# A change to a kernel

A Trainium2 kernel in raw Bass. Each change is traced through the code before it is run; then its result is given, and at the end why.

## The inputs

From the reference program:

~~~python
kernel_name = 'mk_gnn_resnorm_d2_gnn_r8_989f23'
~~~

The reference program's inputs, by name, type and shape:

~~~text
x: float32 [12500, 64]
src: int32 [400000]
dst: int32 [400000]
edge_attr_64: float32 [400000, 64]
L0_gnn_W1_l: float32 [64, 64]
L0_gnn_b1_l: float32 [64]
L0_gnn_W1_r: float32 [64, 64]
L0_gnn_W2_l: float32 [64, 64]
L0_gnn_b2_l: float32 [64]
L0_gnn_W2_r: float32 [64, 64]
L1_gnn_Wq: float32 [64, 64]
L1_gnn_bq: float32 [64]
L1_gnn_Wk: float32 [64, 64]
L1_gnn_bk: float32 [64]
L1_gnn_We: float32 [64, 64]
L1_gnn_be: float32 [64]
L1_gnn_Wv: float32 [64, 64]
L1_gnn_bv: float32 [64]
~~~

## The kernel

This version passes the check below. Parts that the changes do not touch are left out, as marked.

~~~python
from contextlib import ExitStack
import numpy as np
import concourse.bass as bass
from concourse import mybir
F32 = mybir.dt.float32
BF16 = mybir.dt.bfloat16
F16 = mybir.dt.float16
I32 = mybir.dt.int32
ALU = mybir.AluOpType
ACT = mybir.ActivationFunctionType
AX = mybir.AxisListType.X
ENG = mybir.EngineType
P = 128
D = 64
HEADS = 4
HD = D // HEADS
K = 5
SLOTS = 5
# ... lines 19 to 21 left out
CH = 7
SUBS = 5
EE_A, EE_B = 3, 2
AHEAD = 2
SUM_SLOTS = SLOTS - 1
BEHIND = 2
# ... lines 28 to 34 stand in the diff
EPS = 1e-5
def program(nc, x, edges, dst, W1l, b1, W1r, W2l, b2, W2r, Wq, bq, Wk, bk, We, be, Wv, bv, edge_attr, out):
    N = x.shape[0]
    E = dst.shape[0]
    NB = -(-N // P)
    FULL = N // P
    REST = N - FULL * P
    GE = P * K
    G = E // GE
    TURNS = G // SLOTS
    BIG = TURNS // SUBS
    RING = SUBS * SLOTS
    CHUNKS = NB // CH
    WIDE = TURNS // 15 * 15
    ZEROED = NB // (BIG - 1)
    GC = TURNS
    GS = G - GC
    SUM_RING = SUBS * SUM_SLOTS
# ... lines 53 to 63 left out
    with ExitStack() as ctx:
# ... lines 65 to 68 left out
        def sem(name):
            return ctx.enter_context(nc.semaphore(name))
        node_x1 = sb("node_x1", [P, NB, 2 * D + 1], F32)
        node_x = node_x1[:, :, 0:2 * D]
        node_h = sb("node_h", [P, NB, 2 * D], F32)
# ... lines 74 to 78 left out
        kv = sb("kv", [P, SLOTS, K, 2 * D], F32)
# ... lines 80 to 83 left out
        at = EE_A * 2 * PAIRS * D
# ... lines 85 to 96 left out
        kqe = attention_space[:, K * P // 2:].rearrange("p (k f) -> p k f", k=K)
        attrT = sb("attrT", [P, PAIRS, P], F32)
        score = sb("score", [P, K * HEADS], F32)
        clipped = sb("clipped", [P, K * HEADS], F32)
        message = sb("message", [P, SLOTS, K, D], F32)
        def as_hots(tile, first, count=K):
# ... lines 103 to 111 left out
        def spare(count, dt=F32):
            spare_at[0] += count
            assert spare_at[0] <= SLOTS * K * D
            part = late[:, spare_at[0] - count:spare_at[0]]
# ... lines 116 to 121 left out
        rows = spare(D + 1)
        at = EE_A * 2 * PAIRS * D + tiles_a * K * D + NB * ROWS
# ... lines 124 to 127 left out
        assert at + P <= NB * ROW // 2 and kv_at + (SUBS - 1) * P <= SLOTS * K * 2 * D and SUBS == K
        after_h = node_h[:].rearrange("p b f -> p (b f)")
        hot32 = after_h[:, 0:SLOTS * K * P].rearrange("p (u k n) -> p u k n", u=SLOTS, k=K)
        at = SLOTS * K * P
        hot32_x = after_h[:, at:at + K * P].rearrange("p (k n) -> p k n", k=K)
        at += K * P
        hotT_x = after_h[:, at:at + K * P // 2].bitcast(BF16).rearrange("p (k n) -> p k n", k=K)
        at += K * P // 2
        q_block_x = after_h[:, at:at + ROW // 2].bitcast(BF16)
        at += ROW // 2
        edge_ids = after_h[:, at:at + SLOTS * K * P].bitcast(I32).rearrange("p (u e) -> p u e", u=SLOTS)
        at += SLOTS * K * P
        hotT = after_h[:, at:at + SLOTS * K * P // 2].bitcast(BF16).rearrange("p (u k e) -> p u k e", u=SLOTS, k=K)
        at += SLOTS * K * P // 2
# ... lines 142 to 148 stand in the diff
        mid = between[:, CH * 4 * D:CH * 5 * D].rearrange("p (i f) -> p i f", i=CH)
        assert 2 * D == P and CH * 5 * D <= K * NB * W // 2
        total = sb("total", [P, 2, CH], F32)
        raw_queries = message[:].rearrange("p u k d -> p (u k d)")[:, 0:3 * CH * D].rearrange("p (a i f) -> p a i f", a=3, i=CH)
        assert 3 * CH <= SLOTS * K
# ... lines 154 to 161 left out
        assert 10 * D <= CH * 2 * D
# ... lines 163 to 180 left out
        at = 3 * (G + 1)
        irow = later[:, at:at + 4 * G].bitcast(I32).rearrange("p (m g) -> p m g", m=4)
        at += 4 * G
        before = later[:, at:at + G + 1].bitcast(I32)
# ... lines 185 to 195 left out
        table = sb("table", [1, G + QUERIES + 8], I32)
# ... lines 197 to 205 left out
        ps_query = (ps_q, ps_kv[:, 512:1024], ps_e, ps_kv[:, 0:512], ps_sum)
        ps_node = [bank[:, K * D:(K + 1) * D] for bank in ps_query]
        assert len(ps_query) == SLOTS and QUERIES + 1 < SLOTS
        ps_main = [bank[:, half * (D + 1):(half + 1) * (D + 1)] for bank in (ps_sum, ps_q) for half in range(2)]
        ps_extra = ps_hot32[:, 0:D]
# ... lines 211 to 213 left out
        at = 2 * (D + 1)
# ... lines 215 to 220 left out
        weight = ps_t[:, 0:K * HEADS]
        kq = ps_t[:, 64:64 + K * D].rearrange("p (k f) -> p k f", k=K)
# ... lines 223 to 225 left out
        assert sum(count for _, count, _ in kvq_parts) == CH
# ... lines 227 to 233 left out
        for c in range(-1, CHUNKS + 1):
            two_order += [("normed", c - 1, half) for half in range(2) if 0 <= c - 1]
            two_order += [("rows", c + 1, half) for half in range(2) if c + 1 < CHUNKS]
        def two_use(kind, c, half):
            at = two_order.index((kind, c, half))
# ... lines 239 to 244 stand in the diff
        wT = sem("wT")
        w_ready = sem("w_ready")
        setup = sem("setup")
        span_ready = sem("span_ready")
# ... lines 249 to 259 left out
        def hold(engine):
            engine.nop(nofuse=True)
        class Pass:
            def __init__(self, name):
# ... lines 264 to 266 left out
                self.step = sem(f"{name}_step")
                self.added = sem(f"{name}_added")
                if name != "att":
                    self.x_hot, self.x_summed, self.x_added = (sem(f"{name}_x_{n}") for n in ("hot", "summed", "added"))
                    self.pair_hot, self.counted, self.copied = (sem(f"{name}_{n}") for n in ("pair_hot", "counted", "copied"))
                    self.rows, self.row_hot, self.row_summed = (sem(f"{name}_{n}") for n in ("rows", "row_hot", "row_summed"))
                    self.o_got, self.o_hot, self.o_summed, self.o_added, self.o_step = (
                        sem(f"{name}_o_{n}") for n in ("got", "hot", "summed", "added", "step"))
# ... lines 275 to 281 stand in the diff
                    self.scored = sem("att_scored")
                    self.clipped = sem("att_clipped")
                    self.weight = sem("att_weight")
                    self.message = sem("att_message")
        class Stage:
            def __init__(self, name, layer=False, table=False, norm=False):
# ... lines 288 to 290 left out
                if table:
# ... lines 292 to 298 left out
        class Extra:
            def __init__(self):
                self.apart, self.hot_c = sem("x_apart"), sem("x_hot_c")
                self.query = sem("x_query")
                self.hot32, self.summed, self.added = sem("x_hot32"), sem("x_summed"), sem("x_added")
        sum_x, sum_h, att, extra = Pass("sx"), Pass("sh"), Pass("att"), Extra()
# ... lines 305 to 315 left out
        def counted_words(engine, turn, n):
            _, words = nc.values_load_multi_w_load_instructions(
                counted_table[0:1, bass.ds(turn + SUBS, n)],
                engines=[engine], min_val=0, max_val=2**31 - 1,
                skip_runtime_bounds_check_because="any word is one of the table's, which are not negative")
            return [((w >> 15) & 127, (w >> 8) & 127, (w >> 1) & 127, w & 1) for w in words]
        def sum_words(engine, turn, ahead, n):
            _, words = nc.values_load_multi_w_load_instructions(
                sum_table[0:1, bass.ds(turn * SUM_SLOTS + (BEHIND + 1 - ahead), n)],
                engines=[engine], min_val=0, max_val=2**31 - 1,
                skip_runtime_bounds_check_because="any word is one of the table's, which are not negative")
            return [(w & 65535, (w >> 16) & 127, w >> 23) for w in words]
        def group_words(engine, turn, ahead, n):
            _, words = nc.values_load_multi_w_load_instructions(
                table[0:1, bass.ds(turn * SLOTS + (QUERIES + 1 - ahead), n)],
# ... lines 331 to 336 stand in the diff
                tiles_at.setdefault(2 * s + (2 if k < 2 else 3), []).append((s, k))
        copied_at = {2 * s + 4: s for s in range(SUBS)}
        turned_at = {EE_A: (0, 1, 2), EE_B: (0, 2)}
        made_at = {EE_A: (1, 2, 3), EE_B: (2, 3)}
# ... lines 341 to 344 left out
        def block_at(b):
            return nc.s_assert_within(
                b, 0, NB - 1, skip_runtime_bounds_check_because="blocks come from destinations below N, by the table")
        def over_features(a):
            return a.rearrange("p (i o) -> p i o", o=1).to_broadcast([P, CH, D])
        @block.sync
        def _(sp):
# ... lines 352 to 361 left out
            for i, b in enumerate((b1, b2)):
                sp.dma_start(bias[:, i, :], b.rearrange("(o d) -> o d", o=1).to_broadcast([P, D])).then_inc(w_landed, 16)
            def store_rows(d, view, tile, parts):
                with sp.Fori(0, CHUNKS) as c:
                    sp.wait_ge(d.ready, c * parts + parts)
                    sp.dma_start(view[:, bass.ds(c * CH, CH), :], tile[:, bass.ds(c * CH, CH), :]).then_inc(d.stored, 16)
            def load_sources(part, ring, landed, slots, first_group):
                sp.wait_ge(ids_in, 16 * landed)
                first, end = PARTS[part]
                sp.dma_start(src_ids[:, first * slots:end * slots, :],
                             edges_v[:, bass.ds(ring * (SUBS * slots) + (first_group + first * slots), (end - first) * slots), 0:K]).then_inc(ids_in, 16)
            def load_destinations(first, count):
                sp.dma_start(dst_ids[:, bass.ds(first * K, count * K)].rearrange("p (g k) -> p g k", g=count),
                             edges_v[:, bass.ds(first, count), K:2 * K]).then_inc(dst_in, 16)
            def load_edges(ring):
                load_destinations(ring * SUM_RING + GC, SUM_RING)
                load_destinations(ring * SUBS, SUBS)
                sp.dma_start(counted_src[:, bass.ds(ring * (SUBS * K), SUBS * K)].rearrange("p (g k) -> p g k", g=SUBS),
                             edges_v[:, bass.ds(ring * SUBS, SUBS), 0:K]).then_inc(dst_in, 16)
            def load_attr(e, per):
                sp.dma_start(attr[:, 0:per, 0:K * D], attr_v[:, bass.ds(e, per), :]).then_inc(attr_in, 16)
            def feed_sums(p, phase, first_e, per):
# ... lines 384 to 396 left out
                with sp.Fori(0, BIG - 2) as T:
                    if not phase:
# ... lines 399 to 402 left out
                if not phase:
                    sp.wait_ge(dst_in, 16 * 3 * BIG)
                    sp.dma_start(dst_ids[:, G * K:].rearrange("p (g k) -> p g k", g=AHEAD), edges_v[:, 0:AHEAD, K:2 * K]).then_inc(dst_in, 16)
                for T in (BIG - 2, BIG - 1):
                    for j in range(SUBS):
                        refill(j, T, (T + 1) % BIG, T + 1, T * SUBS + j + 1 < TURNS, not (phase and T == BIG - 1))
                if phase:
                    for part in range(len(PARTS)):
# ... lines 411 to 449 stand in the diff
            sp.wait_ge(be_stored, 16)
            for i in range(2 * PAIRS):
                sp.dma_start(be_parts[0:SPLIT, i, :], be_dram).then_inc(be_landed, 16)
            load_sources(1, 0, 1, SUM_SLOTS, GC)
# ... lines 454 to 457 left out
            feed_sums(sum_h, 1, EE_A * TURNS, EE_B)
            store_rows(d_kvq, kv_rows_v, node_h, len(kvq_parts))
            feed_attention(att)
            with sp.Fori(0, CHUNKS - 1) as c:
                sp.wait_ge(d_end.normed, c + 1)
                sp.dma_start(out_full[:, bass.ds(c * CH, CH), :], node_x[:, bass.ds(c * CH, CH), D:2 * D]).then_inc(d_end.stored, 16)
            sp.wait_ge(d_end.normed, CHUNKS)
            sp.dma_start(out_full[:, (CHUNKS - 1) * CH:FULL, :], node_x[:, (CHUNKS - 1) * CH:FULL, D:2 * D]).then_inc(d_end.stored, 16)
            sp.dma_start(out[FULL * P:N, :], node_x[0:REST, FULL, D:2 * D]).then_inc(d_end.stored, 16)
            sp.wait_ge(d_end.stored, 16 * (CHUNKS + 1))
        @block.gpsimd
        def _(pool):
# ... lines 470 to 483 left out
            def gather(p, through, phase, table_rows, into, width):
# ... lines 485 to 488 left out
                def beyond_windows(T, j):
                    skipped, _, _, some = counted_words(ENG.Pool, T * SUBS + j, 1)[0]
                    with pool.If(some):
                        pool.wait_ge(p.number, T * NUMBERS + NUMBERS)
                        pool.wait_ge(p.o_added, skipped * NB + 1)
                        hold(pool)
                        for k in range(K):
                            row_gather(into[:, SLOTS, k, 0:width], ring_src[:, j * K + k:j * K + k + 1], p.o_got)
                def ring(T, first_slots_free, slots):
                    for j in range(SUBS):
                        for part, (first, _) in enumerate(PARTS):
                            if j == first:
                                pool.wait_ge(ids_in, T * (16 * len(PARTS)) + 16 * (phase * BIG * len(PARTS) + part + 1))
                        for u in range(slots):
# ... lines 503 to 509 stand in the diff
                                if first_slots_free and at == min(beyond_at):
                                    pool.wait_ge(table_ready, 1)
                                beyond_windows(T, beyond_at[at])
                            for k in range(K):
                                row_gather(into[:, at % SLOTS, k, 0:width], src_ids[:, at, k:k + 1], p.got[at % SLOTS])
                if phase == 2:
                    with pool.Fori(0, BIG) as T:
                        ring(T, False, SLOTS)
                elif phase:
# ... lines 519 to 524 left out
            def scale(c, d):
                pool.wait_ge(d.rooted, c + 1)
                z = node_x[:, c * CH:(c + 1) * CH, D:2 * D]
                nc.gpsimd.tensor_tensor(z, z, over_features(std[:, c * CH:(c + 1) * CH]), ALU.mult).then_inc(d.normed, 1)
# ... lines 529 to 553 left out
        def _(pe):
# ... lines 555 to 559 left out
            for i in range(3):
                last = nc.tensor.transpose(ps_t[0:D, 512 + i * D:512 + (i + 1) * D], w_in[:, 4 + i, :], ident[0:D, 0:D])
            last.then_inc(wT, 1)
# ... lines 563 to 583 left out
            def sum_pairs(p, phase, first_e, per, nodes, width, rows_there, there):
# ... lines 585 to 611 left out
                def sum_beyond(T, s):
                    skipped, _, _, some = counted_words(ENG.PE, T * SUBS + s, 1)[0]
# ... lines 614 to 622 left out
                with pe.Fori(0, BIG) as T:
                    for j in range(SUBS):
                        t = T * SUBS + j
                        words = sum_words(ENG.PE, t, 0, SUM_SLOTS)
                        for u in range(SUM_SLOTS):
                            at = j * SUM_SLOTS + u
                            before, first, more = words[u]
# ... lines 630 to 660 left out
            def layer_one(d):
                def turn(c):
                    pe.wait_ge(d.meant, c + 1)
                    for half, (first, end, bank) in enumerate(one_banks[c % 2]):
                        if c >= 2:
                            pe.wait_ge(d.copied, 2 * (c - 2) + half + 1)
                        turn_blocks(node_x, c, first, end, bank, d.turned)
# ... lines 668 to 680 left out
            def layer_two(d, kvq):
                def turn(kind, c):
                    if kind == "rows":
                        pe.wait_ge(d.meant, c + 1)
                    else:
                        pe.wait_ge(d.normed, c + 1)
                    for half, (first, end) in enumerate(HALVES):
                        at, bank = two_use(kind, c, half)
                        if at >= 3:
                            pe.wait_ge(d.copied, at - 2)
                        if kind == "rows":
                            turn_blocks(node_h, c, first, end, bank, d.turned)
                        else:
                            turn_blocks(node_x, c, first, end, bank[0:D], d.turned, slice(D, 2 * D))
                def multiply(c):
                    pe.wait_ge(d.copied, two_use("rows", c, 1)[0] + 1)
# ... lines 697 to 713 left out
                for c in range(CHUNKS):
                    multiply(c)
                    if c > 0:
                        turn("normed", c - 1)
                    if c + 1 < CHUNKS:
                        turn("rows", c + 1)
                    if c > 0:
                        keys_values_queries(c - 1)
                turn("normed", CHUNKS - 1)
                keys_values_queries(CHUNKS - 1)
            def query_rows(to, turned, block_rows):
                for k in range(K):
                    for s in range(SPLIT):
                        mm = nc.tensor.matmul(to[:, k * D:(k + 1) * D], turned[:, k, :], block_rows[:, s * D:(s + 1) * D],
# ... lines 728 to 738 stand in the diff
                nc.tensor.matmul(ps_query[u][:, 0:1], ones16[:], zeros16[:, 0:1], start=False, stop=True).then_inc(p.query, 1)
            def sum_messages(to, one_hots, messages):
                for k in range(K):
# ... lines 742 to 755 stand in the diff
                        pe.wait_ge(p.message, g + SLOTS)
# ... lines 757 to 765 stand in the diff
                with pe.Fori(0, TURNS - 1) as t:
                    turn(t, False)
# ... lines 768 to 774 stand in the diff
            layer_one(d_one)
            sum_pairs(sum_h, 1, EE_A * TURNS, EE_B, node_h, D, d_one.ready, CHUNKS)
            layer_two(d_two, d_kvq)
            attend(att, extra)
        @block.scalar
        def _(act):
# ... lines 781 to 785 left out
            nc.scalar.dma_start(node_x[:, 0:FULL, D:2 * D], x_full).then_inc(x_in, 16)
            nc.scalar.dma_start(node_x[0:REST, FULL, D:2 * D], x_rest).then_inc(x_in, 16)
# ... lines 788 to 795 left out
            def square(c, d, into):
                act.wait_ge(d.centred, c + 1)
                nc.scalar.activation(into, node_x[:, c * CH:(c + 1) * CH, D:2 * D], ACT.Square).then_inc(d.squared, 1)
# ... lines 799 to 801 left out
            def layer_two(d, kvq):
# ... lines 803 to 810 left out
                def keys_and_values(c):
                    act.wait_ge(kvq.product, c + 1)
                    for first, count, part in kvq_parts:
                        nc.scalar.copy(node_h[:, c * CH + first:c * CH + first + count, :],
                                       part[:, 0:count * 3 * D].rearrange("p (i f) -> p i f", i=count)[:, :, 0:2 * D]).then_inc(kvq.ready, 1)
# ... lines 816 to 828 left out
            def edge_tiles(p, first_e, per, parts_before):
                def copy_counts(T, s):
                    if s == 0:
                        act.wait_ge(p.rows, T + 1)
# ... lines 833 to 844 left out
                with act.Fori(0, BIG) as T:
                    for part, (first, end) in enumerate(PARTS):
# ... lines 847 to 862 left out
                        nc.scalar.dma_start(ee_v[:, bass.ds(T * (SUBS * per) + (first_e + first * per), (end - first) * per), :],
                                            ee_out[part][:, 0:(end - first) * per, :]).then_inc(ee_stored, 16)
            edge_tiles(sum_x, 0, EE_A, 0)
            layer_one(d_one)
            edge_tiles(sum_h, EE_A * TURNS, EE_B, BIG * len(PARTS))
# ... lines 868 to 870 left out
            p, x = att, extra
            def block_edges(apart, into, ids, b, done, count, ready):
                nc.scalar.activation(apart, ids, ACT.Square, bias=opposite[:, bass.ds(b, 1)]).then_inc(done, 1)
                act.wait_ge(done, count)
# ... lines 875 to 889 stand in the diff
                        hold(act)
# ... lines 891 to 910 stand in the diff
            nc.scalar.activation(unused[:], zero[:], ACT.Sqrt)
            for c in range(CHUNKS):
                square(c, d_end, squares[:, c * CH:(c + 1) * CH, :])
                if c > 0:
# ... lines 915 to 917 left out
        def _(dve):
            v = nc.vector
            class Steps:
                def __init__(self, s, base=0):
                    self.s, self.base, self.n = s, base, 0
                def link(self, ins):
                    ins.then_inc(self.s, 1)
# ... lines 925 to 936 stand in the diff
                for _ in range(FREE):
                    v.engine_nop().then_inc(p.summed, 1)
                for _ in range(K):
                    v.engine_nop().then_inc(p.counted, 1)
                for one in (p.copied, p.rows, p.o_added):
                    v.engine_nop().then_inc(one, 1)
            for _ in range(SLOTS - 1):
                v.engine_nop().then_inc(att.message, 1)
            v.memset(node_x[:, FULL, :], 0.0).then_inc(consts, 1)
            v.memset(node_x[:, 0:FULL, 0:D], 0.0)
            v.memset(degree[:], 0.0)
            v.memset(node_x1[:, :, 2 * D:], 1.0)
# ... lines 949 to 983 left out
            v.engine_nop().then_inc(w_ready, 1)
# ... lines 985 to 1023 left out
            def one_hot(g, b, into):
                return v.scalar_tensor_tensor(into, dst_ids[:, bass.ds(g * K, K)].rearrange("p (k o) -> p k o", o=1).to_broadcast([P, K, P]),
                                              base[:, bass.ds(b, 1)], columns.rearrange("p (o n) -> p o n", o=1).to_broadcast([P, K, P]),
                                              ALU.subtract, ALU.is_equal)
# ... lines 1028 to 1059 left out
            def beyond_window(p, T, s, nodes, count_edges):
                skipped, _, _, some = counted_words(ENG.DVE, T * SUBS + s, 1)[0]
# ... lines 1062 to 1087 left out
            def add_windows(p, T, which, last_add, nodes, count_edges):
                words = counted_words(ENG.DVE, T * SUBS - SUBS, SUBS)
# ... lines 1090 to 1098 left out
            def further(p, word, g, nodes, count_edges):
                before, first, more = word
# ... lines 1101 to 1113 left out
            def sum_ring(p, T, nodes, count_edges):
                ring_numbers(p, T)
                for j in range(SUBS):
                    t = T * SUBS + j
                    words = sum_words(ENG.DVE, t, BEHIND + 1, SUM_SLOTS + 2 * BEHIND + 1)
                    for u in range(SUM_SLOTS):
# ... lines 1120 to 1126 left out
                        if at % 2:
                            dve.wait_ge(p.hot, g + 1)
                            added = add_two(p, words[u:u + 2], at - 3, T * (SUM_RING // 2) + at // 2 + 1, nodes, count_edges)
# ... lines 1130 to 1137 left out
            def sum_pairs(p, nodes, count_edges, destinations_follow):
# ... lines 1139 to 1155 left out
                words = sum_words(ENG.DVE, TURNS, BEHIND + 1, BEHIND + 1)
# ... lines 1157 to 1161 left out
                added = add_two(p, words[1:], 2, GS // 2 + 1, nodes, count_edges)
# ... lines 1163 to 1167 left out
                for which in range(2):
                    add_windows(p, BIG, which, added, nodes, count_edges)
                    added = v.engine_nop()
            def mean(c, d, nodes):
                sums = nodes[:, c * CH:(c + 1) * CH, 0:D]
                v.tensor_tensor(sums, sums, over_features(degree[:, c * CH:(c + 1) * CH]), ALU.mult).then_inc(d.meant, 1)
            def centre(c, d):
# ... lines 1175 to 1177 left out
                v.scalar_tensor_tensor(z, over_features(total[:, c % 2]), -1.0 / D, z, ALU.mult, ALU.add).then_inc(d.centred, 1)
            def variance(c, d, squared):
                of = var[:, c * CH:(c + 1) * CH]
                dve.wait_ge(d.squared, c + 1)
                v.tensor_reduce(of, squared, AX, ALU.add).then_inc(d.spread, 1)
                dve.wait_ge(d.spread, c + 1)
                v.tensor_scalar(of, of, 1.0 / D, EPS, ALU.mult, ALU.add).then_inc(d.var, 1)
            def inverse_root(c, d):
                dve.wait_ge(d.std, c + 1)
                of = std[:, c * CH:(c + 1) * CH]
                v.reciprocal(of, of).then_inc(d.rooted, 1)
# ... lines 1189 to 1197 left out
            for c in range(CHUNKS):
                h = node_h[:, c * CH:(c + 1) * CH, D:2 * D]
                dve.wait_ge(d_one.product, c + 1)
                v.tensor_tensor(h, products_in(one_products[c % 2]), bias[:, 0:1, :].to_broadcast([P, CH, D]), ALU.add).then_inc(d_one.read, 1)
# ... lines 1202 to 1217 left out
            for c in range(CHUNKS):
                z = node_x[:, c * CH:(c + 1) * CH, D:2 * D]
                dve.wait_ge(d_two.product, c + 1)
                v.tensor_tensor(z, z, products_in(ps_q), ALU.add).then_inc(d_two.read, 1)
# ... lines 1222 to 1230 left out
            st.link(v.tensor_copy(columns, iota[:]))
            dve.wait_ge(split_done, CHUNKS)
            dve.wait_ge(d_kvq.stored, 16 * CHUNKS)
            hold(dve)
# ... lines 1235 to 1296 stand in the diff
                if c > 0:
                    variance(c - 1, d_end, squares[:, (c - 1) * CH:c * CH, :])
                if c > 1:
                    inverse_root(c - 2, d_end)
# ... lines 1301 to 1303 left out
def kernel(**inputs):
    import concourse.bacc as bacc
    from concourse.bass_utils import run_bass_kernel_spmd as run
    E = inputs["src"].shape[0]
    ids = [np.asarray(inputs[n]).reshape(E // (P * K), P, K) for n in ("src", "dst")]
    arrays = {"x": inputs["x"], "edges": np.concatenate(ids, axis=2), "dst": inputs["dst"]}
# ... lines 1310 to 1324 left out
~~~

## The check

Each version is built for the chip and then run in the instruction-level simulator with its race detector on. The run must end, and the outputs must be finite and agree with the reference within bounds. A version can fail by a data race, a semaphore race, a deadlock, NaN or inf, wrong values, a read of memory that it has not written, or a refusal by the build. The simulator fills memory that was never written with NaN and refuses most reads of bytes that still belong to an earlier tile. The race detector takes semaphore waits and drains, with what follows from them, as order. Queue order serves between TensorE's matmuls and transposes, except in the row-tile case below; on another engine it does not order a compute instruction's write after an earlier compute instruction's read, whatever the distance. It also counts as data races, when nothing orders them, two engines on one PSUM bank and 32-partition quadrant, reads included; two matmuls from different row tiles of one tiling mode into one bank and quadrant; and two Pool instructions in which different Q7 cores both read or both write the same 16 partitions, the cores being counted from each operand's start partition. A wait on an engine's compute instruction covers its earlier compute instructions. Most reads of SBUF or PSUM bytes last written under another tensor's name are refused, padding included.

## Change 1, to the kernel above

~~~diff
--- before.py
+++ after.py
@@ -28,7 +28,8 @@
 WINDOW_HOTS, WINDOWS_SUMMED = 1, (3, 7)
 FREE = SLOTS - 1
 QUERIES = 3
-QUERIED = 1
+QUERIED = 5
+PREPARED = 1
 W = 10
 NUMBERS = 4
 PARTS = ((0, 3), (3, 5))
@@ -142,7 +143,11 @@
         q_block = after_h[:, at:at + SLOTS * ROW // 2].bitcast(BF16).rearrange("p (u f) -> p u f", u=SLOTS)
         at += SLOTS * ROW // 2
         apart, apart_x = after_h[:, at:at + K * P], after_h[:, at + K * P:at + 2 * K * P]
-        assert at + 2 * K * P <= NB * 2 * D
+        at += 2 * K * P
+        LISTED = G + QUERIES + 8
+        block_list = after_h[0:1, at:at + LISTED].bitcast(I32)
+        row_list = after_h[0:1, at + LISTED:at + 2 * LISTED].bitcast(I32)
+        assert at + 2 * LISTED <= NB * 2 * D
         squares = after_h[:, NB * D:].rearrange("p (b f) -> p b f", b=NB)
         stage = between[:, 0:CH * 2 * D].rearrange("p (i f) -> p i f", i=CH)
         stageT = between[:, CH * 2 * D:CH * 4 * D].rearrange("p (i f) -> p i f", i=CH)
@@ -239,6 +244,7 @@
             first, end = HALVES[half]
             return at, two_banks[at % 3][:, 0:(end - first) * P]
         x_in = sem("x_in")
+        lists_ready = sem("lists_ready")
         w_landed = sem("w_landed")
         dst_landed = sem("dst_landed")
         consts = sem("consts")
@@ -275,7 +281,8 @@
                     self.number = sem(f"{name}_number")
                 else:
                     self.ee = [sem(f"att_ee{i}") for i in range(len(PARTS))]
-                    self.ids = [sem(f"att_ids{u}") for u in range(SLOTS)]
+                    self.ids = [sem(f"att_ids{i}") for i in range(len(PARTS))]
+                    self.keyed, self.reduced = sem("att_keyed"), sem("att_reduced")
                     self.apart = sem("att_apart")
                     self.hot_c = sem("att_hot_c")
                     self.query = sem("att_query")
@@ -331,6 +338,16 @@
                 engines=[engine], min_val=0, max_val=2**31 - 1,
                 skip_runtime_bounds_check_because="any word is one of the table's, which are not negative")
             return [(w & 65535, (w >> 16) & 127, w >> 23) for w in words]
+        def listed(engine, words, turn, ahead, n, least, most):
+            _, values = nc.values_load_multi_w_load_instructions(
+                words[0:1, bass.ds(turn * SLOTS + (QUERIES + 1 - ahead), n)],
+                engines=[engine], min_val=least, max_val=most,
+                skip_runtime_bounds_check_because="the lists hold blocks of nodes and the rows' places, by the table")
+            return values
+        def split_word(w):
+            return w & 65535, (w >> 16) & 127, w >> 23
+        def raw_words(engine, turn, ahead, n):
+            return listed(engine, table, turn, ahead, n, 0, 2**31 - 1)
         tiles_at = {}
         for s in range(SUBS):
             for k in range(K):
@@ -411,39 +428,40 @@
                         load_sources(part, 0, 2 * (2 * BIG) + part, SLOTS, 0)
             def feed_attention(p):
                 sp.wait_ge(d_kvq.stored, 16 * CHUNKS)
-                def load_ids(g, u):
-                    sp.dma_start(edge_ids[:, u, :], dst[bass.ds(g * GE, GE)].rearrange("(o e) -> o e", o=1).to_broadcast([P, GE])).then_inc(p.ids[u], 16)
-                def reload_ids(g, u):
-                    sp.wait_ge(p.hot_c, g + 2)
-                    load_ids(g + SLOTS, u)
+                def load_ids(t, part):
+                    first, end = PARTS[part]
+                    sp.dma_start(edge_ids[:, first:end, :].rearrange("p u e -> p (u e)"),
+                                 dst[bass.ds((t * SLOTS + first) * GE, (end - first) * GE)].rearrange("(o e) -> o e", o=1).to_broadcast([P, (end - first) * GE])
+                                 ).then_inc(p.ids[part], 16)
+                def reload_ids(t, part):
+                    sp.wait_ge(p.hot_c, t * SLOTS + (PARTS[part][1] - SLOTS + 1 + PREPARED))
+                    load_ids(t, part)
                 def products(t, part):
                     first, end = PARTS[part]
                     sp.wait_ge(p.message, t * SLOTS + end)
                     sp.dma_start(ee_in[:, first:end].rearrange("p u k f -> p u (k f)"),
                                  ee_v[:, bass.ds(t * SLOTS + first, end - first), :]).then_inc(p.ee[part], 16)
-                def turn(t, ids):
-                    for u in range(SLOTS):
-                        if u < ids:
-                            reload_ids(t * SLOTS + (u + QUERIES), (u + QUERIES) % SLOTS)
-                        for part, (_, end) in enumerate(PARTS):
-                            if u + 1 == end:
-                                products(t + 1, part)
-                for u in range(SLOTS):
-                    load_ids(u, u)
+                def turn(t, last):
+                    reload_ids(t + 1, 1)
+                    products(t + 1, 0)
+                    if not last:
+                        reload_ids(t + 2, 0)
+                    products(t + 1, 1)
+                for part in range(len(PARTS)):
+                    load_ids(0, part)
                 sp.wait_ge(ee_stored, 16 * 2 * BIG * len(PARTS) + 16)
                 for part in range(len(PARTS)):
                     products(0, part)
-                for g in range(QUERIES):
-                    reload_ids(g, g)
+                reload_ids(1, 0)
                 with sp.Fori(0, BIG - 1) as T:
                     for j in range(SUBS):
-                        turn(T * SUBS + j, SLOTS)
+                        turn(T * SUBS + j, False)
                         for part, (_, end) in enumerate(PARTS):
                             if j + 1 == end:
                                 load_sources(part, T + 1, 2 * (2 * BIG + T + 1) + part, SLOTS, 0)
                 with sp.Fori(TURNS - SUBS, TURNS - 2) as t:
-                    turn(t, SLOTS)
-                turn(TURNS - 2, SLOTS - QUERIES)
+                    turn(t, False)
+                turn(TURNS - 2, True)
             load_edges(0)
             sp.wait_ge(be_ready, 1)
             sp.dma_start(be_dram.rearrange("s d -> (s d)").rearrange("(o f) -> o f", o=1), be_split[:].rearrange("o s d -> o (s d)")).then_inc(be_stored, 16)
@@ -503,7 +521,8 @@
                             at = j * slots + u
                             if phase == 2 and at % 2 == 0:
                                 pool.wait_ge(p.query, T * RING + (at + QUERIED))
-                            if not (first_slots_free and at < SLOTS):
+                                hold(pool)
+                            if not (first_slots_free and at < SLOTS) and not (phase == 2 and at % 2 == 0):
                                 pool.wait_ge(through, T * (SUBS * slots) + at + 1)
                                 hold(pool)
                             if phase < 2 and at in beyond_at:
@@ -728,11 +747,11 @@
                                               start=False, stop=False)
                 return mm
             def queries(p, x, g, u, word):
-                pe.wait_ge(p.hot_c, g + 1)
+                pe.wait_ge(p.hot_c, g + (PREPARED + 1))
                 nc.tensor.matmul(ps_query[u][:, 0:K * D], ones16[:], zeros16[:], start=True, stop=False)
                 query_rows(ps_query[u], hotT[:, u], q_block[:, u])
-                before, first, more = word
-                with pe.If(more):
+                with pe.If(word):
+                    before, first, more = split_word(word)
                     with pe.Fori(0, more) as j:
                         pe.wait_ge(x.hot_c, before + j + 1)
                         query_rows(ps_query[u], hotT_x, q_block_x).then_inc(x.query, 1)
@@ -742,14 +761,14 @@
                     mm = nc.tensor.matmul(to, one_hots[:, k, :], messages[:, k, :], start=(k == 0), stop=(k == K - 1))
                 return mm
             def extra_sums(x, word, u):
-                before, first, more = word
-                with pe.If(more):
+                with pe.If(word):
+                    before, first, more = split_word(word)
                     with pe.Fori(0, more) as j:
                         pe.wait_ge(x.hot32, before + j + 1)
                         sum_messages(ps_extra, hot32_x, message[:, u]).then_inc(x.summed, 1)
             def attend(p, x):
                 def turn(t, last):
-                    words = group_words(ENG.PE, t, 1, SLOTS + QUERIES + 1)
+                    words = raw_words(ENG.PE, t, 1, SLOTS + QUERIES + 1)
                     for u in range(SLOTS):
                         g = t * SLOTS + u
                         of = (u - 1) % SLOTS
@@ -757,9 +776,10 @@
                         sum_messages(ps_node[(u + QUERIES) % SLOTS], hot32[:, of], message[:, of])
                         extra_sums(x, words[u], of)
                         if not (last and u + QUERIES >= SLOTS):
-                            pe.wait_ge(p.scored, g + 1)
+                            pe.wait_ge(p.scored, g + QUERIED)
                             queries(p, x, g + QUERIES, (u + QUERIES) % SLOTS, words[u + QUERIES + 1])
-                words = group_words(ENG.PE, 0, 0, QUERIES)
+                pe.wait_ge(lists_ready, 1)
+                words = raw_words(ENG.PE, 0, 0, QUERIES)
                 for g in range(QUERIES):
                     nc.tensor.matmul(ps_node[g], ones16[:], zeros16[:, 0:D], start=True, stop=True)
                     queries(p, x, g, g, words[g])
@@ -768,7 +788,7 @@
                 turn(TURNS - 1, True)
                 pe.wait_ge(p.message, G + SLOTS)
                 sum_messages(ps_node[QUERIES], hot32[:, SLOTS - 1], message[:, SLOTS - 1]).then_inc(p.summed, 1)
-                extra_sums(x, group_words(ENG.PE, TURNS, 1, 1)[0], SLOTS - 1)
+                extra_sums(x, raw_words(ENG.PE, TURNS, 1, 1)[0], SLOTS - 1)
             pe.wait_ge(table_ready, 1)
             pe.wait_ge(be_landed, 16 * 2 * PAIRS)
             sum_pairs(sum_x, 0, 0, EE_A, node_x1, D + 1, x_in, 32)
@@ -875,15 +895,16 @@
                 nc.scalar.activation(into, apart.rearrange("n (e k) -> n k e", k=K), ACT.Relu, bias=unit[:], scale=-1.0).then_inc(ready, 1)
             def block_queries(into, b):
                 nc.scalar.copy(into.rearrange("p (a f) -> p a f", a=1), node_q[:, bass.ds(b, 1), :])
-            def prepare(g, turn, u, word):
-                before, first, more = word
-                act.wait_ge(p.ids[u], turn * 16 + 16)
+            def prepare(g, turn, u, b, word):
+                for part, (first_u, _) in enumerate(PARTS):
+                    if u == first_u:
+                        act.wait_ge(p.ids[part], turn * 16 + 16)
                 hold(act)
-                block_queries(q_block[:, u], block_at(first))
-                if not (isinstance(g, int) and g == 0):
-                    act.wait_ge(p.hot_c, g)
-                block_edges(apart, hotT[:, u], edge_ids[:, u], block_at(first), p.apart, g + 1, p.hot_c)
-                with act.If(more):
+                block_queries(q_block[:, u], block_at(b))
+                act.wait_ge(p.hot_c, g + PREPARED)
+                block_edges(apart, hotT[:, u], edge_ids[:, u], block_at(b), p.apart, g + (PREPARED + 1), p.hot_c)
+                with act.If(word):
+                    before, first, more = split_word(word)
                     with act.Fori(0, more) as j:
                         n = before + j
                         act.wait_ge(x.query, n + 1)
@@ -891,20 +912,23 @@
                         block_queries(q_block_x, block_at(first + j + 1))
                         block_edges(apart_x, hotT_x, edge_ids[:, u], block_at(first + j + 1), x.apart, n + 1, x.hot_c)
             def weights(t, last):
-                words = group_words(ENG.Activation, t, -(QUERIES + 1), SLOTS)
+                blocks = listed(ENG.Activation, block_list, t, -(QUERIES + 1), SLOTS, 0, NB - 1)
+                words = raw_words(ENG.Activation, t, -(QUERIES + 1), SLOTS)
                 for u in range(SLOTS):
                     g = t * SLOTS + u
-                    act.wait_ge(p.clipped, g + 1)
+                    act.wait_ge(p.clipped, g + QUERIED + 1)
                     nc.scalar.activation(weight, clipped[:], ACT.Exp).then_inc(p.weight, 1)
                     ahead = u + QUERIES + 1
                     if not (last and ahead >= SLOTS):
                         act.wait_ge(p.query, g + QUERIED + 1)
-                        prepare(g + (QUERIES + 1), t + ahead // SLOTS, ahead % SLOTS, words[u])
+                        prepare(g + (QUERIES + 1), t + ahead // SLOTS, ahead % SLOTS, blocks[u], words[u])
             act.wait_ge(d_kvq.stored, 16 * CHUNKS)
             nc.scalar.activation(unused[:], var[:, 0:1], ACT.Exp)
-            words = group_words(ENG.Activation, 0, 0, QUERIES + 1)
+            act.wait_ge(lists_ready, 1)
+            blocks = listed(ENG.Activation, block_list, 0, 0, QUERIES + 1, 0, NB - 1)
+            words = raw_words(ENG.Activation, 0, 0, QUERIES + 1)
             for g in range(QUERIES + 1):
-                prepare(g, 0, g, words[g])
+                prepare(g, 0, g, blocks[g], words[g])
             with act.Fori(0, TURNS - 1) as t:
                 weights(t, False)
             weights(TURNS - 1, True)
@@ -925,12 +949,15 @@
                     self.n += 1
                     dve.wait_ge(self.s, self.base + self.n)
             st = Steps(setup)
-            v.engine_nop().then_inc(att.scored, 1)
             v.engine_nop().then_inc(ee_stored, 16)
             for s in (ee_copied, ee_made, sum_x.x_added, sum_h.x_added):
                 v.engine_nop().then_inc(s, 1)
-            for _ in range(QUERIED):
-                v.engine_nop().then_inc(att.query, 1)
+            for s in (att.query, att.scored, att.keyed, att.reduced, att.clipped, att.weight):
+                for _ in range(QUERIED):
+                    v.engine_nop().then_inc(s, 1)
+            for s in (att.apart, att.hot_c):
+                for _ in range(PREPARED):
+                    v.engine_nop().then_inc(s, 1)
             v.engine_nop().then_inc(extra.added, 1)
             v.engine_nop().then_inc(extra.query, 1)
             for p in (sum_x, sum_h):
@@ -1235,62 +1262,73 @@
             v.memset(message[:, SLOTS - 1], 0.0)
             v.memset(hot32[:, SLOTS - 1], 0.0).then_inc(att.message, 1)
             p, x = att, extra
-            def score_edges(s, u, g):
-                s.link(v.tensor_tensor(kq, kv[:, u, :, 0:D], ps_query[u][:, 0:K * D].rearrange("p (k f) -> p k f", k=K), ALU.mult))
+            v.tensor_single_scalar(block_list, table[:], 16, ALU.logical_shift_right)
+            st.link(v.tensor_single_scalar(row_list, table[:], 1 << 23, ALU.is_ge))
+            st.link(v.tensor_single_scalar(block_list, block_list, 127, ALU.bitwise_and))
+            st.link(v.tensor_single_scalar(row_list, row_list, -1, ALU.mult))
+            st.link(v.tensor_tensor(table[:], table[:], row_list, ALU.bitwise_and))
+            v.tensor_scalar(row_list, block_list, 2 * D + 1, D, ALU.mult, ALU.add).then_inc(lists_ready, 1)
+            dve.wait_ge(lists_ready, 1)
+            def score_edges(u, g):
+                v.tensor_tensor(kq, kv[:, u, :, 0:D], ps_query[u][:, 0:K * D].rearrange("p (k f) -> p k f", k=K), ALU.mult).then_inc(p.keyed, 1)
+                dve.wait_ge(p.keyed, g + QUERIED + 1)
                 v.tensor_tensor(kqe, ee_in[:, u], kq, ALU.mult).then_inc(p.scored, 1)
-                dve.wait_ge(p.scored, g + 2)
-                s.link(v.tensor_reduce(score[:], kqe.rearrange("p k (h f) -> p (k h) f", h=HEADS), AX, ALU.add))
+                dve.wait_ge(p.scored, g + QUERIED + 1)
+                v.tensor_reduce(score[:], kqe.rearrange("p k (h f) -> p (k h) f", h=HEADS), AX, ALU.add).then_inc(p.reduced, 1)
+                dve.wait_ge(p.reduced, g + QUERIED + 1)
                 v.tensor_scalar(clipped[:], score[:], -5.0, 5.0, ALU.max, ALU.min).then_inc(p.clipped, 1)
             def weigh(u, g):
-                dve.wait_ge(p.weight, g + 1)
+                dve.wait_ge(p.weight, g + QUERIED + 1)
                 v.tensor_tensor(
                     message[:, u].rearrange("p k (h f) -> p k h f", h=HEADS),
                     kv[:, u, :, D:2 * D].rearrange("p k (h f) -> p k h f", h=HEADS),
                     weight.rearrange("p (k h o) -> p k h o", k=K, o=1).to_broadcast([P, K, HEADS, HD]), ALU.mult).then_inc(p.message, 1)
-            def add_sums(b, sums):
-                nodes = node_x[:, bass.ds(block_at(b), 1), D:2 * D]
-                return v.tensor_tensor(nodes, nodes, sums.rearrange("p (o f) -> p o f", o=1), ALU.add)
+            node_rows = node_x1[:].rearrange("p b f -> p (b f)")
+            def add_sums(row, sums):
+                nodes = node_rows[:, bass.ds(nc.s_assert_within(
+                    row, D, (NB - 1) * (2 * D + 1) + D, skip_runtime_bounds_check_because="rows come from blocks below NB, by the table"), D)]
+                return v.tensor_tensor(nodes, nodes, sums, ALU.add)
             def extra_sums(word, g):
-                before, first, more = word
-                with dve.If(more):
+                with dve.If(word):
+                    before, first, more = split_word(word)
                     with dve.Fori(0, more) as j:
                         n = before + j
                         b = block_at(first + j + 1)
                         one_hot(nc.s_assert_within(g, 0, G - 1, skip_runtime_bounds_check_because="the table's first words are 0"), b, hot32_x).then_inc(x.hot32, 1)
-                        dve.wait_ge(x.added, n + 1)
                         dve.wait_ge(x.summed, n + 1)
-                        add_sums(b, ps_extra).then_inc(x.added, 1)
+                        add_sums(b * (2 * D + 1) + D, ps_extra).then_inc(x.added, 1)
+                        dve.wait_ge(x.added, n + 2)
+                        hold(dve)
             def score_turn(t, last):
-                words = group_words(ENG.DVE, t, QUERIES + 1, QUERIES + 1 + SLOTS + 1)
+                blocks = listed(ENG.DVE, block_list, t, -1, SLOTS, 0, NB - 1)
+                rows_of = listed(ENG.DVE, row_list, t, QUERIES + 1, SLOTS, 0, NB * (2 * D + 1))
+                words = raw_words(ENG.DVE, t, 1, SLOTS)
                 for u in range(SLOTS):
                     g = t * SLOTS + u
-                    s = Steps(p.step, g * 2)
                     dve.wait_ge(p.got[u], t * (16 * K) + 16 * K)
                     hold(dve)
                     for part, (first, _) in enumerate(PARTS):
                         if u == first:
                             dve.wait_ge(p.ee[part], t * 16 + 16)
                     dve.wait_ge(p.query, g + QUERIED + 1)
-                    score_edges(s, u, g)
+                    score_edges(u, g)
                     if not (last and u + 1 == SLOTS):
-                        one_hot(g + 1, block_at(words[u + QUERIES + 2][1]), hot32[:, (u + 1) % SLOTS])
-                    dve.wait_ge(x.added, words[u + QUERIES][0] + 1)
-                    add_sums(words[u][1], ps_node[u])
+                        one_hot(g + 1, block_at(blocks[u]), hot32[:, (u + 1) % SLOTS])
+                    add_sums(rows_of[u], ps_node[u])
                     weigh(u, g)
-                    extra_sums(words[u + QUERIES], g - 1)
-            one_hot(0, block_at(group_words(ENG.DVE, 0, 0, 1)[0][1]), hot32[:, 0])
+                    extra_sums(words[u], g - 1)
+            one_hot(0, block_at(listed(ENG.DVE, block_list, 0, 0, 1, 0, NB - 1)[0]), hot32[:, 0])
             with dve.Fori(0, TURNS - 1) as t:
                 score_turn(t, False)
             score_turn(TURNS - 1, True)
-            words = group_words(ENG.DVE, TURNS, QUERIES + 1, QUERIES + 2)
+            rows_of = listed(ENG.DVE, row_list, TURNS, QUERIES + 1, QUERIES + 1, 0, NB * (2 * D + 1))
+            words = raw_words(ENG.DVE, TURNS, 1, 1)
             dve.wait_ge(p.message, G + SLOTS)
-            dve.wait_ge(x.added, words[QUERIES][0] + 1)
             dve.wait_ge(p.summed, 1)
             for i in range(QUERIES + 1):
-                add_sums(words[i][1], ps_node[i]).then_inc(p.added, 1)
+                add_sums(rows_of[i], ps_node[i]).then_inc(p.added, 1)
                 dve.wait_ge(p.added, i + 1)
-            extra_sums(words[QUERIES], G - 1)
-            dve.wait_ge(x.added, words[QUERIES + 1][0] + 1)
+            extra_sums(words[0], G - 1)
             hold(dve)
             for c in range(CHUNKS):
                 centre(c, d_end)
~~~

### Trace

1. The hunks in order.
- Constants: QUERIED goes 1→5, PREPARED=1 is new.
- Layout: block_list and row_list are int32 views on partition 0 of node_h, behind apart_x, with the assert moved.
- Semaphores: lists_ready, att_keyed and att_reduced are new; att_ids shrinks from 5 to 2.
- Helpers: listed, split_word and raw_words.
- sync: edge_ids is loaded per part (slots 0..2, 3..4).
- gpsimd: even slots in phase 2 lose the message wait.
- PE: waits are shifted, and If tests the raw word.
- ACT: waits are shifted, and blocks come from block_list.
- DVE: pre-increments, list building, per-group semaphores instead of step, add_sums by row, fewer x.added waits.

2. Layout. Up to `apart_x` the fixed parts come to 3200+640+320+3200+1600+1280 = 10240 words plus six ROW/2 parts. ROW's value is not printed, so the new assert `at + 2 * LISTED <= NB * 2 * D` cannot be totalled. The lists overlap no earlier part, since `at` is advanced past both apart regions. `squares` may cover them, but it is written after d_end.centred. That follows DVE's last loads, and DVE's p.weight waits cover ACT's last loads.

3. Building the lists. DVE is past d_kvq.stored and hold, so node_h is free. Shift reads table and writes block_list with no increment. The linked is_ge comes next, and its wait covers the shift. Then `& 127`, `* -1` and the AND into table each wait. The mask is -1 where w ≥ 2^23, else 0. In fp32 every integer below 2^24 is exact, and larger ones stay above the bound, so the comparison is right. The bitwise AND works on raw bits, as the Trainium skill's DVE scalar operands page says. Rows are block*129+64: small, exact, and equal to the start of columns D:2D of the node_x1 row. The increment of lists_ready follows, and PE, ACT and DVE all wait for 1 before any load.

Could table[:] include words never written? The old ACT load reached index G+7 of a table of G+11 words. The writes of the last three are in left-out lines, so this is not closed by printed code.

4. Indices. Group g sits at word g+4. ACT with ahead -4 starts at 5t+8, group 5t+4, matching prepare(g+4). PE with ahead 1 starts at group 5t-1: words[u] is g-1 and words[u+4] is g+3. DVE: blocks[u] is g+1, rows_of[u] is g-4, words[u] is g-1. At the tail, rows_of holds G-4..G-1 for banks 0..3. PE puts group g' in bank (g'+4)%5, so G-1 goes to bank 3, agreeing. Groups -4..-1 read zero words, row 64, and add zeroed sums.

5. Pool. Slot `at` needs message at-5 finished, count at+1. Even slots now have only `p.query, T * RING + (at + QUERIED)`: five pre-increments plus queries 0..at-1. Query at-1 is issued by PE in turn at-4, after `p.message` ≥ (at-4)+5 = at+1. At at=4 this is query 3 after message ≥5, the initial memset. At at=6 it is query 5 after message ≥7, groups 0 and 1, and slot 1 is free. At T=1, at=0: queries up to 24 imply message ≥26, group 20, slot 0. At at=0 and 2 of the first ring, the old message counts 1 and 3 were met by the opening nops, so they carried nothing about the attention phase. The removed wait follows from the remaining one.

6. Edge ids. Group k is counted at hot_c = k+2. `reload_ids(t, part)` waits for 5t+end-3, which is group 5(t-1)+end, one past the last slot of the part; that covers the If reads of edge_ids by the last slot. Prologue: reload(1,0) waits 5, groups 0..3, exactly what ACT prepares before its loop. Turn 0: reload(1,1) waits 7, group 5, whose ids are part 0 of turn 1, already requested; ACT reaches it after clipped 1. Then products(1,0) waits message 8, group 2. reload(2,0) waits 10, group 8, whose ids are reload(1,1). products(1,1) waits message 10. No cycle. The last turn drops only reload(TURNS,0), and Fori's last trip TURNS-3 has loaded (TURNS-1,0). Two loads on one ids semaphore are never in flight together: the second needs a hot_c behind the ACT wait for the first.

7. ACT. prepare(g) waits hot_c g+1, so g-1 is done; g=0 is met by the pre-increment. apart waits g+2 = 1+(g+1). hotT slot g%5 was read by query g-5, and the weights loop waits for query g-4. clipped and weight both have five pre-increments and waits of g+6: exact.

8. DVE chain. keyed, scored, reduced: five before, wait g+6 each. Write after read must be checked, since queue order does not serve. kq(g+1) follows the scored wait. kqe(g+1) follows the reduced wait. score(g+1) overwrites what clipped(g) read; weigh(g) waited for weight g, which came after ACT saw clipped g. clipped(g+1) after Exp(g) is closed by the same wait. Each instruction has at most one PSUM tensor input.

9. PE and banks. `p.scored, g + QUERIED` means scores up to g-1, as 1 and g+1 did. ps_node[g%5] is read after query g, hence after the sum of g-4. PE returns to that bank in turn g+2 after message g+1, which covers DVE's read. hot32 and message slots are rewritten after query g, behind PE's sum of g-4, while the slots held g-4 (hot32) and g-5 (message).

10. Dropped x.added waits. Could two updates of one node row be unordered? From add_sums(g) to add_sums(g+1) lies the keyed wait, covering the earlier add. From add_sums(g) to the first extra add lies x.summed, which follows x.hot32 from a one_hot issued after add_sums. After every extra add there is `x.added, n + 2`, exact with one pre-increment. hot32_x is rewritten only after x.summed. The tail adds wait one by one, and the last extra sums follow them. The order survives.

11. Semaphore number: +3 and -3. Pre-increments on att.weight, att.query and att.hot_c come from DVE's opening, before the other engines reach their attention phase through DVE's later signals.

12. Weighing: no printed line yields a fault. Residual risks are the space assert and the three end words of table. The riskiest new access is Pool's gather into kv at even `at`; it is closed by PE's `p.message` wait ahead of the query. A pass is expected.

Verdict before the run: it passes the check (chance of passing: 80 in 100).

### Result

The version passed the check.

## Why change 1 passed

A near version failed with a data race:

~~~text
RaceCondition: Single-core race (core 0)
WRITE(node_h) without proper synchronization with prior op READ(node_h) which is Activation instruction #2385, but this WRITE is only synchronized with Activation instructions through #2383. The current op is SDMA packets on HWDGE queue of SP (qSPDynamicHW) engines 0,1,2,3,4,5,6,7,8,9,10,11,12,13,14,15 (#559 on engine 0).
Prior Instruction I-9032 : ACT Activation out=[dt.float32@node_h_set+10176:[[12544, 128], [1, 640]]] in=[dt.int32@node_h_set+6816:[[12544, 128], [1, 640]], dt.float32@opposite_set:R[Activation_tmp_9030][[98, 128], [1, 1]], 1, 0] func=ActivationFunctionType.Square  update:S[x_apart]++1
[cut]
~~~

From that version to this one:

~~~diff
--- before.py
+++ after.py
@@ -435,5 +435,5 @@
                                  ).then_inc(p.ids[part], 16)
                 def reload_ids(t, part):
-                    sp.wait_ge(p.hot_c, t * SLOTS + (PARTS[part][1] - SLOTS + PREPARED))
+                    sp.wait_ge(p.hot_c, t * SLOTS + (PARTS[part][1] - SLOTS + 1 + PREPARED))
                     load_ids(t, part)
                 def products(t, part):
~~~

The tightest place is the reuse of `edge_ids`. `prepare` reads slot u twice: in the main `block_edges`, which ends by raising `p.hot_c` to k+2 for group k, and again under `act.If(word)`, after that increment. Reloading a part behind a wait on `p.hot_c` therefore needs the count of the group after its last slot.

`reload_ids` waits for `t * SLOTS + (PARTS[part][1] - SLOTS + 1 + PREPARED)`, or 5t+end-3. That is group 5(t-1)+end, one past the last slot. The check's rule that a wait on an engine's compute instruction covers its earlier compute instructions brings in the extra reads.

The near version lacks the `+ 1`. For part 1 it waits for 5t+1, the main increment of group 5t-1 in slot 4. Its message names that case. The prior ACT Square #2385 updates `x_apart`, so it is the extra read. It writes +10176, which is `apart_x`. It reads +6816, 2560 words (4 slots of 640) past the start of `edge_ids` at 4256, hence slot 4. SP's DMA was ordered only through #2383. That the DMA is the part 1 reload is likely; the message does not give its destination slice.

The dropped Pool wait holds by the code: query at-1 is issued after `p.message` reaches at+1.

On a chip. No chip run of this version is shown, and a pass in the simulator leaves that open.

The trace in hindsight. The forecast was right. Step 6 decided it: it put the wait at group 5(t-1)+end and said this "covers the If reads of edge_ids by the last slot", the very read the near version exposes. Step 12 ranked Pool's gather as the riskiest access instead; that wait closes too. The result settles step 2's open space assert and step 3's doubt about the last words of `table`, both resting on left-out values or lines. With the message's row of 12544 words and `apart_x` at 10176, the lists start at 10816, which leaves 1728 words for both.

To carry over. When a buffer's reload moves to a coarser or shifted wait, find the last read of each slot, conditional reads after the counted increment included, and check that the awaited value lies past it.
